# A change to a kernel

A Trainium2 kernel in raw Bass. Each change is traced through the code before it is run; then its result is given, and at the end why.

## The inputs

From the reference program:

~~~python
kernel_name = 'mk_gnn_preln_d4_gnn_r32_9c6296'
~~~

The reference program's inputs, by name, type and shape:

~~~text
x: float32 [3125, 128]
src: int32 [50000]
dst: int32 [50000]
edge_attr_16: float32 [50000, 16]
edge_attr_4: float32 [50000, 4]
edge_attr_8: float32 [50000, 8]
node_type_4: int32 [3125]
L1_gnn_W1: float32 [160, 128]
L1_gnn_b1: float32 [128]
L1_gnn_W2: float32 [128, 128]
L1_gnn_b2: float32 [128]
L2_gnn_W_l: float32 [128, 128]
L2_gnn_b_l: float32 [128]
L2_gnn_W_r: float32 [128, 128]
L2_gnn_b_r: float32 [128]
L2_gnn_att: float32 [4, 32]
L2_gnn_bias: float32 [128]
L3_gnn_W_up_s: float32 [32, 32]
L3_gnn_W_up_v: float32 [32, 32]
L3_gnn_W_r1: float32 [8, 8]
L3_gnn_W_r2: float32 [8, 128]
L3_gnn_W_dn_s: float32 [64, 64]
L3_gnn_W_dn_v: float32 [64, 32]
L3_gnn_W_sk_s: float32 [4, 32, 64]
L3_gnn_W_sk_v: float32 [4, 32, 32]
~~~

## The kernel

This version passes the check below. Parts that the changes do not touch are left out, as marked.

~~~python
from contextlib import ExitStack
import concourse.bass as bass
from concourse import mybir
F32 = mybir.dt.float32
BF16 = mybir.dt.bfloat16
I32 = mybir.dt.int32
F32R = mybir.dt.float32r
ALU = mybir.AluOpType
ACT = mybir.ActivationFunctionType
AX = mybir.AxisListType.X
P = 128
NODES, D = 3125, 128
# ... lines 13 to 15 left out
NT = -(-EDGES // P)
NV = NT + NBLK - 1
VB = 5
NB = NV // VB
# ... lines 20 to 25 left out
LAST = ((NB - 1) % DEPTH, (NB - 1) // DEPTH)
VG = -(-NV // P)
VW = VG * P
# ... lines 29 to 36 left out
FIRST = 5
# ... lines 38 to 46 left out
SUBS = NPAD // SUBW
# ... lines 48 to 51 left out
SBLK = -(-SLOTS // PER_BLK)
OBLK = SBLK - NBLK
NVA = NT + SUBS - 1
AV = 7
AB = -(-NVA // AV)
GA = -(-(NVA + 1) // P)
# ... lines 58 to 61 left out
RING = 3
# ... lines 63 to 66 left out
NSRC = 448
# ... lines 68 to 76 left out
assert GRP * NSRC >= NODES and all((s * 73 + 36) >> 11 == s * SUBW // NSRC for s in range(SUBS))
assert NB * VB == NV and (NB - PEEL) % DEPTH == 0 and AV <= BANKS - 1 and AB * AV < GA * P and SLOTS % 2 == 0 and NVA == NT + SUBS - 1 and SPAN * P <= 4096 and SUBS % PER_BLK == 0 and OBLK == 2 and OVER < P
def gnn_program(nc, x, edge_ids, last_dst, edge_attrs, species, w1a, w1b, b1, w2, row_params, wlr, wup,
                wr1, wr2, wdn_a, wdn_b, wsk, out):
    ctx = ExitStack()
    with ctx:
# ... lines 83 to 102 left out
        with nc.sbuf_tensor("ALL_R", [P, ALL_W], F32R) as ALL_R:
# ... lines 104 to 109 left out
        with nc.sbuf_tensor("HOT_R", [P, 2 * VB * NSRC], F32R) as HOT_R:
# ... lines 111 to 113 left out
        EI = place("EI", [P, 5, VW])
# ... lines 115 to 127 left out
        block_words = sb("block_words", [1, NB], I32)
# ... lines 129 to 132 left out
        iota_h = sb("iota_h", [P, NSRC + P], mybir.dt.int16)
# ... lines 134 to 160 left out
        def view(t, offset, dims, parts=P, dt=None):
            t, at = t if isinstance(t, tuple) else (t, 0)
            width = 1
            for n in t.shape[1:]:
                width *= n
            return bass.AP(t, offset + at, [[width, parts]] + [list(d) for d in dims])
        def adj(slot):
            return lambda c, m: exact((RX, slot * ABLK + c * m), [[1, m]])
        def first_adj(b):
            at = b % RING * P if b < NBLK else (RING + b - NBLK) * P
            return lambda c, m: exact((RX, c * WIDE + at), [[1, m]])
        H0 = view(HB, 0, [[HW, NBLK], [1, HW]])
        HIGH0_AT = 2 * VB * NSRC
# ... lines 174 to 184 left out
        def sel_tile(m):
            return EI, m % SEL_RING * P
        def exact(at, dims, parts=P):
            tensor, offset = at
            name = [n for n, u in (("HB", HB), ("RX", RX), ("SCR", SCR), ("AT", AT), ("EI", EI), ("G", G), ("begins", begins)) if u is tensor][0]
# ... lines 190 to 197 left out
        KS = view(OH, 0, [[NVA + 1, 2], [1, NVA + 1]])
        WORD_AT = RING * ABLK
# ... lines 200 to 206 left out
        WIDE = (RING * PER_BLK + OVER) * SUBW
        KEY_AT = 22 * (NV + 1)
        assert NBLK * WIDE <= SIZES["RX"][1] + NPAD + 1280 and ROWS * (NV + 1) - KEY_AT >= 16 * KEYS // 2
        assert all((m * 171 >> 12) == m // (RING * PER_BLK) for m in range(SUBS))
# ... lines 211 to 225 left out
        holds, used = [None] * RING, [-1] * RING
        for i in range(LAYERS):
            nodes = list(range(NBLK)) if i % 2 else list(range(NBLK - 1, -1, -1))
            for b in list(range(NBLK, SBLK)) + nodes:
                n = len(STEPS)
                fetch, last = 0, -1
                if n < FIRST:
                    STEPS.append((i, b, None, 0, -1))
                    continue
                if b not in holds:
                    r = min(range(RING), key=lambda q: used[q])
                    last, holds[r] = max(used[r], FIRST - 1), b
# ... lines 238 to 243 left out
        stored = lambda r: len(range(r, SBLK, RING))
        SPREAD = FULL - FIRST
        BATCH_OF = [list(range(NB * (n - FIRST) // SPREAD, NB * (n + 1 - FIRST) // SPREAD)) if FIRST <= n < FULL else [] for n in range(N_STEP)]
        assert sum(BATCH_OF, []) == list(range(NB))
# ... lines 248 to 258 left out
        assert 2 * NSRC + LA <= 1280
# ... lines 260 to 274 left out
        def fill_copy(f):
            g, j = FILLS[f]
            n = 1 if j == 1 else 4
            if j < 2:
                w = P
                dst = view(EI, 4 * j * VW + g * P, [[VW, n], [1, w]])
# ... lines 281 to 285 left out
        def hot_src(p, q):
            return HOT_R[:, (p * VB + q) * NSRC:(p * VB + q + 1) * NSRC]
# ... lines 288 to 376 left out
        assert SKIP_STEP * (NBLK + 1) < NB - DEPTH
# ... lines 378 to 384 left out
        def s(name):
            if name not in S:
                S[name] = sem(name)
            return S[name]
        block = ctx.enter_context(nc.Block())
        def batches(eng, body):
            for k in range(NB):
                body(k, k % DEPTH, k // DEPTH)
        uses = lambda p: (NB - 1 - p) // DEPTH + 1
# ... lines 394 to 410 left out
        def _(sp):
# ... lines 412 to 418 left out
            sp.dma_start(rowi[:, 2 * NT:2 * NT + VW], block_of_visit.rearrange("g v -> (g v)").rearrange("(o n) -> o n", o=1)).then_inc(s("blocks_in"), 16)
# ... lines 420 to 433 left out
            for b in range(SBLK):
                copied = sp.value_load(store_words[0:1, b:b + 1], min_val=PER_BLK // 2, max_val=SLOTS // 2) if b < NBLK else SLOTS // 2
                sp.wait_ge(s("pair_copied"), copied)
                at = b % RING * P if b < NBLK else (RING + b - NBLK) * P
                m = ROWS_OF[b]
                sp.dma_start(adjacency[b][:, 0:NBLK * m].rearrange("p (c n) -> p c n", c=NBLK), wide(at, m).bitcast(F32)).then_inc(s(f"block_moved{b % RING}"), 16)
            for r in range(RING):
                sp.wait_ge(s(f"block_moved{r}"), 16 * stored(r))
            sp.wait_ge(s("vectors_moved"), 16)
            for n, (i, b, slot, fetch, last) in enumerate(STEPS):
                if n == 2 * SBLK + RING + 1:
                    sp.wait_ge(s("block_updated"), 2 * NBLK)
                    sp.dma_start(view(AT, (SH + 1) * (NV + 1), [[1, 3 * (NV + 1)]]), vector_rows).then_inc(s("vectors_moved"), 16)
                if fetch:
                    sp.wait_ge(s("block_summed"), last + 1)
                    m = NBLK * ROWS_OF[b]
                    sp.dma_start(exact((RX, slot * ABLK), [[1, m]]).bitcast(F32), adjacency[b][:, 0:m]).then_inc(s(f"block_moved{slot}"), 16)
# ... lines 451 to 457 left out
            sp.wait_ge(s("attrs_summed"), NB)
            sp.dma_start(view(AT, SPECIES_AT + NPAD + SPECIES * OUTW, [[1, VW]], 1).bitcast(I32),
                         block_of_visit.rearrange("g v -> (g v)").rearrange("(o n) -> o n", o=1)).then_inc(s("blocks_in"), 16)
            for i in range(2):
                src = XL
                for c in range(CHUNKS):
                    sp.wait_ge(s("table_ready"), CHUNKS * i + c + 1)
                    sp.dma_start(tables[i][c * CB * P:(c + 1) * CB * P, :].rearrange("(b p) d -> p b d", p=P),
                                 src[:, c * CB:(c + 1) * CB]).then_inc(s("table_written"), 16)
                if i == 0:
                    sp.wait_ge(s("attrs_summed"), NB)
                    sp.dma_start(view(AT, SPECIES_AT, [[1, NPAD]]).bitcast(I32), species.partition_broadcast(P)).then_inc(s("species_loaded"), 16)
                    sp.dma_start(view(AT, SKIP_AT, [[1, SPECIES * OUTW]]), wsk).then_inc(s("species_loaded"), 16)
                    sp.dma_start(radial, radial_rows.rearrange("v (a e) -> (v a) e", e=P)[0:RG * P, :].rearrange("(g p) e -> p g e", p=P)).then_inc(s("radial_loaded"), 16)
                    sp.wait_ge(s("radial_zeroed"), 1)
                    for j in range(VPG):
                        sp.dma_start(wr1_s[8 * j:8 * j + 8, 8 * j:8 * j + 8], wr1.rearrange("(a q) c -> a q c", q=VB)[:, 0, 0:8]).then_inc(s("radial_loaded"), 16)
                    for k in range(NS + DEPTH):
                        if k < NS:
                            if k >= DEPTH:
                                sp.wait_ge(s("z_hot"), k - DEPTH + 1)
                            w = SIZE[k] * P
                            sp.dma_start(near(k % DEPTH)[:, 0:w], dst_in_block[k * SB * P:k * SB * P + w].partition_broadcast(P)).then_inc(s(f"near_in{k % DEPTH}"), 16)
                        if k >= DEPTH:
                            n = k - DEPTH
                            slot, w = n % ROWS_RING, SIZE[n] * D
                            sp.wait_ge(s(f"score_gathered{slot}"), 16 * SB * (n // ROWS_RING) + 16 * SIZE[n])
                            sp.dma_start(gathered_rows[:, n * SB * D:n * SB * D + w], score_rows(slot).rearrange("p a b -> p (a b)")[:, 0:w]).then_inc(s(f"rows_stored{slot}"), 16)
                            for j in sums_at(n + 2):
                                load_rows(j)
                        if k == SP_HIDDEN:
                            sp.wait_ge(s("radial_hidden_ready"), RG // 2)
                            sp.dma_start(radial_hidden.rearrange("(g p) e -> p g e", p=P), radial).then_inc(s("hidden_stored"), 16)
                    for k in range(NS + 2, N_STEPS):
                        for j in sums_at(k):
                            load_rows(j)
                    for i in range(ROWS_RING):
                        sp.wait_ge(s(f"rows_stored{i}"), 16 * len(range(i, NS, ROWS_RING)))
                    sp.wait_ge(s("hidden_stored"), 16)
                if i == 1:
                    def load_hidden(k, p, m):
                        if late(k, DEPTH):
                            sp.wait_ge(s("conv_weights_made"), k - DEPTH + 1)
                        sp.dma_start(bc(SCR, CH_AT + p * P, [[1, P]], 8 * VB),
                                     radial_hidden[bass.ds(k * 8 * VB, 8 * VB), :]).then_inc(s(f"hidden_back{p}"), 16)
                    batches(sp, load_hidden)
            for piece_no, (b0, b1) in enumerate(END_PARTS):
                b1 = min(b1, NBLK - 1)
                sp.wait_ge(s("result_ready"), piece_no + 1)
                sp.dma_start(out[b0 * P:b1 * P, :].rearrange("(b p) d -> p b d", p=P), X[:, b0:b1, :]).then_inc(s("out_written"), 16)
            sp.dma_start(out[(NBLK - 1) * P:NODES, :], X[0:NODES - (NBLK - 1) * P, NBLK - 1, :]).then_inc(s("out_written"), 16)
            sp.wait_ge(s("out_written"), 16 * (len(END_PARTS) + 1))
            sp.wait_ge(s("table_written"), written(2))
        @block.gpsimd
        def _(pool):
            pool.memset(X[:, NBLK - 1, :], 0.0).then_inc(s("constants_made"), 1)
            pool.iota(iota_i[:], pattern=[[1, P]], base=0, channel_multiplier=0).then_inc(s("constants_made"), 1)
            pool.iota(tvi[:], pattern=[[P, VG]], base=0, channel_multiplier=1).then_inc(s("constants_made"), 1)
            pool.iota(stvi[:], pattern=[[P, GA]], base=0, channel_multiplier=1).then_inc(s("constants_made"), 1)
            pool.iota(rowi[:, NT:2 * NT], pattern=[[1, NT]], base=0, channel_multiplier=0).then_inc(s("constants_made"), 1)
            pool.memset(ident[:], 0.0).then_inc(s("constants_made"), 1)
            pool.memset(ones_row[:], 1.0).then_inc(s("constants_made"), 1)
            pool.memset(AT[:, 16:17, :], 1.0).then_inc(s("constants_made"), 1)
            pool.iota(iota_h[:, 0:NSRC], pattern=[[1, NSRC]], base=1, channel_multiplier=0).then_inc(s("constants_made"), 1)
            pool.iota(iota_h[:, NSRC:NSRC + P], pattern=[[1, P]], base=0, channel_multiplier=0).then_inc(s("constants_made"), 1)
            pool.memset(zeros_b[:], 0.0).then_inc(s("constants_made"), 1)
            pool.wait_ge(s("constants_made"), 6)
            pool.affine_select(out=ident[:], in_=ident[:], compare_op=ALU.not_equal, fill=1.0, base=0,
                               pattern=[[-1, P]], channel_multiplier=1).then_inc(s("constants_made"), 1)
            pool.wait_ge(s("pairs_found"), 1)
            for g in range(GA):
                at = bass.IndirectOffsetOnAxis(ap=stvi[:, g:g + 1], axis=0)
                pool.indirect_dma_start(built_ids(g), None, edge_ids, at).then_inc(s("built_ids_in"), 16)
            pool.wait_ge(s("tiles_found"), 1)
            for g in range(VG):
                at = bass.IndirectOffsetOnAxis(ap=tvi[:, g:g + 1], axis=0)
                pool.indirect_dma_start(id_rows(g), None, edge_ids, at).then_inc(s("ids_in"), 16)
            for g in range(VG):
                at = bass.IndirectOffsetOnAxis(ap=tvi[:, g:g + 1], axis=0)
                if g >= 2:
                    pool.wait_ge(s("fill_turned"), 5 * (g - 1))
                    pool.wait_ge(s(f"radial_rows_stored{g % 2}"), 16 * (g // 2))
# ... lines 540 to 545 stand in the diff
                if k >= ROWS_RING:
                    pool.wait_ge(s("z_read"), k - ROWS_RING + 1)
                    pool.wait_ge(s(f"rows_stored{i}"), 16 * m)
                for q in range(SIZE[k]):
                    v = SB * k + q
                    pool.indirect_dma_start(score_rows(i)[:, q], None, tables[0],
                                            bass.IndirectOffsetOnAxis(ap=src_idx[:, v:v + 1], axis=0)).then_inc(s(f"score_gathered{i}"), 16)
            pool.wait_ge(s("species_loaded"), 32)
            pool.tensor_copy(view(AT, SPECIES_AT, [[1, NPAD]]), view(AT, SPECIES_AT, [[1, NPAD]]).bitcast(I32)).then_inc(s("species_ready"), 1)
            for i, name in ((1, "conv"),):
                pool.wait_ge(s("table_written"), written(i + 1))
                def gather(k, p, m):
                    if late(k, DEPTH):
                        pool.wait_ge(s("messages_ready"), k - DEPTH + 1)
                    for q in range(VB):
                        pool.indirect_dma_start(G[:, p, q, :], None, tables[i],
                                                bass.IndirectOffsetOnAxis(ap=src_idx[:, VB * k + q:VB * k + q + 1], axis=0)
                                                ).then_inc(s(f"{name}_gathered{p}"), 16)
                batches(pool, gather)
        @block.scalar
        def _(act):
            load_all(act)
            def deviation(n):
                act.wait_ge(s("var_ready"), n + 1)
                act.activation(small[:, 4, :], small[:, 3, :], ACT.Sqrt).then_inc(s("std_ready"), 1)
            def norm_part(n):
                to = H0[:, :, 0:D] if n == 0 else H
                if n:
                    deviation(n)
                act.wait_ge(s("norm_scales"), n + 1)
                for b in range(4 * ACT_GROUPS):
                    ins = act.activation(to[:, b, :], X[:, b, :], ACT.Relu, bias=small[:, 2, b:b + 1], scale=small[:, 5, b:b + 1])
                    if b % 4 == 3:
                        ins.then_inc(s("normed_act"), 1)
            def copy_fills(first, last):
                for f in range(first, last):
                    act.wait_ge(s("fill_turned"), f + 1)
                    dst, src = fill_copy(f)
                    act.copy(dst, src).then_inc(s("fill_copied_act"), 1)
            act.wait_ge(s("constants_made"), 11)
            copy_fills(0, KINDS_AT)
            for g in range(GA):
                w = min(P, NVA + 1 - g * P)
                act.wait_ge(s("keys_turned"), g + 1)
                act.copy(KS[:, :, g * P:g * P + w], PS[:, key_bank(g), 0:2 * P].rearrange("p (j v) -> p j v", j=2)[:, :, 0:w]).then_inc(s("keys_copied"), 1)
            copy_fills(KINDS_AT, LAST_ATTRS)
            deviation(0)
            copy_fills(LAST_ATTRS, N_FILL)
            act.wait_ge(s("fill_copied_act"), N_FILL)
            zeros2 = view(zeros_b, 0, [[0, 2], [1, KEYS]])
            for j in range(BANKS // 2):
                act.copy(banks(j), zeros2).then_inc(s("banks_zeroed"), 2)
            norm_part(0)
            def copy_means(g):
                w = min(4, NBLK - 4 * g) * P
                act.wait_ge(s("means_turned"), g + 1)
                act.copy(view(SCR, g * 512, [[1, w]], 32), PS[0:32, 4 + g % 2, 0:w]).then_inc(s("mt_ready"), 1)
            def copy_picked(g):
                act.wait_ge(s("mt_ready"), 7 + g)
                act.wait_ge(s("src_means_picked"), g + 2)
                act.copy(view(SCR, g * NSRC, [[1, NSRC]], 16), PS[0:16, 6 + g % 2, 0:NSRC]).then_inc(s("mt_ready"), 1)
            def dst_hot(k):
                p = k % 2
                if k >= 2:
                    act.wait_ge(s("attrs_summed"), k - 1)
                act.copy(attr_parts(p)[:, :, 0:16], view(AT, VB * k, [[1, VB], [NV + 1, 16]]))
                for q in range(VB):
                    ins = act.activation(OHD(p)[:, q], iota[:], ACT.Abs, bias=view(EI, 3 * VW + VB * k + q, [[1, 1]]), scale=-1.0)
                ins = act.activation(hot_src(p, VB - 1), iota_h[:, 0:NSRC], ACT.Abs, bias=view(EI, 2 * VW + VB * k + VB - 1, [[1, 1]]), scale=-1.0)
                ins.then_inc(s("dst_hot"), 1)
                act.wait_ge(s("dst_hot"), 2 * k + 1)
                act.activation(hot_src(p, VB - 1), hot_src(p, VB - 1), ACT.Relu, bias=1.0, scale=-1.0)
                act.activation(OHD(p), OHD(p), ACT.Relu, bias=1.0, scale=-1.0).then_inc(s("dst_hot"), 1)
            def copy_low(n):
                i, b = STEPS[n][0:2]
                w = HW if i == 0 else D
                act.wait_ge(s("block_summed"), n + 1)
# ... lines 623 to 625 left out
            def select_over(n):
                i, b = STEPS[n][0:2]
                u = n - OBLK * (i + 1)
                if u >= 2:
                    act.wait_ge(s("block_summed"), (u - 2) // NBLK * SBLK + OBLK + (u - 2) % NBLK + 1)
# ... lines 631 to 636 left out
            for j in range(SLOTS // 2):
                word = act.value_load(pair_words[0:1, j:j + 1], min_val=0, max_val=(RING * PER_BLK + OVER) << 16)
                act.wait_ge(s("visit_built"), (word & 1023) + 1)
                b = 2 * j // PER_BLK
                if 2 * j % PER_BLK == 0 and RING <= b < NBLK:
                    act.wait_ge(s(f"block_moved{b % RING}"), 16 * (b // RING))
# ... lines 643 to 650 left out
            for n in range(N_STEP):
                if n + 1 < N_STEP:
                    if STEPS[n + 1][1] < NBLK:
                        select_over(n + 1)
                    if n + 1 == FIRST:
                        for r in range(RING):
                            act.wait_ge(s(f"block_moved{r}"), 16 * stored(r))
                        act.wait_ge(s("block_summed"), FIRST)
# ... lines 659 to 674 left out
            def sum_one_hot(j):
# ... lines 676 to 679 left out
                for q in range(n):
                    ins = act.activation(hot[:, q], iota[:], ACT.Abs, bias=view(EI, 3 * VW + v + q, [[1, 1]]), scale=-1.0)
# ... lines 682 to 722 left out
            def weights_and_hot(k, p):
# ... lines 724 to 727 left out
                for q in range(VB):
                    ins = act.activation(OH[:, p, q, :], iota[:], ACT.Abs, bias=view(EI, 3 * VW + VB * k + q, [[1, 1]]), scale=-1.0)
# ... lines 730 to 738 left out
            weights_and_hot(NB - 1, LAST[0])
# ... lines 740 to 754 left out
        def _(dve):
# ... lines 756 to 815 left out
            dve.tensor_tensor(begun, view(jumps, 0, [[0, 2], [1, OVER]]), view(bv, 0, [[1, 2], [0, OVER]]), ALU.is_equal)
# ... lines 817 to 825 left out
            done(dve.scalar_tensor_tensor(turn, turn, -float(RING * PER_BLK), stv[:, 2, 0:2], ALU.mult, ALU.add))
            done(dve.tensor_tensor(stv[:, 3, 0:2], stv[:, 1, 0:2], turn, ALU.subtract))
            done(dve.tensor_scalar(stv[:, 3, 0:2], stv[:, 3, 0:2], float(RING * PER_BLK - 1), None, ALU.add))
# ... lines 829 to 846 left out
            dve.tensor_scalar(stv[:, 2, 0:2], stv[:, 2, 0:2], float(NVA), None, ALU.min).then_inc(s("merge_found"), 1)
# ... lines 848 to 890 left out
            for g in range(GA):
                dve.scalar_tensor_tensor(key_rows(g)[:, 0:P], view(HB, (2 * GA + g) * P, [[1, P]]), stv[:, 3, g:g + 1], view(HB, g * P, [[1, P]]),
                                         ALU.is_equal, ALU.mult).then_inc(s("keys_ready"), 1)
# ... lines 894 to 896 left out
            done(dve.tensor_copy(block_words[:], view(begins, B0, [[VB, NB]], 1).bitcast(I32)))
            for q in range(1, VB):
                done(dve.tensor_scalar(rowi[:, 0:NB], view(begins, B0 + q, [[VB, NB]], 1).bitcast(I32), 5 * q, None, ALU.logical_shift_left))
                done(dve.tensor_tensor(block_words[:], block_words[:], rowi[:, 0:NB], ALU.bitwise_or))
# ... lines 901 to 917 left out
            dve.tensor_scalar(st[2], vc, -float(NSRC), 1.0, ALU.mult, ALU.add)
            done(dve.scalar_tensor_tensor(vc, vb, -64.0, vc, ALU.mult, ALU.add))
            dve.tensor_tensor(st[2], st[2], st[0], ALU.add)
            dve.tensor_scalar(st[1], vc, 64.0, None, ALU.add)
            dve.tensor_scalar(invalid_neg[:], vb, 1.0, BIG, ALU.subtract, ALU.mult)
            done(dve.tensor_tensor(va, id_part(1), id_part(2), ALU.not_equal))
            dve.tensor_tensor(st[4], va, vb, ALU.mult).then_inc(s("kinds_ready"), 1)
            dve.wait_ge(s("kinds_ready"), 1)
            dve.wait_ge(s("x_loaded"), 32)
            norm(0)
            dve.wait_ge(s("fill_copied_act"), N_FILL)
            dve.tensor_copy(src_idx[:], EI[:, 0, 0:NV + 1]).then_inc(s("idx_made"), 1)
            dve.wait_ge(s("constants_made"), 8)
            def one_hot(dst, kind, k):
                return dve.tensor_tensor(dst, view(iota, 0, [[0, VB], [1, P]]), view(EI, kind * VW + VB * k, [[1, VB], [0, P]]), ALU.is_equal)
            dve.wait_ge(s("constants_made"), 10)
            dve.wait_ge(s("keys_copied"), GA)
            for i in range(2):
                dve.wait_ge(s(f"radial_rows_stored{i}"), 32)
            for v in range(NVA):
                if v >= HOTS:
                    dve.wait_ge(s("visit_built"), v - HOTS + 1)
                dve.tensor_scalar(src_hot(v), iota_h[:, NSRC:NSRC + P], KS[:, 1, v:v + 1], None, ALU.is_equal)
                dve.tensor_scalar(key_hot(v), iota_h[:, 0:KEYS], KS[:, 0, v:v + 1], None, ALU.is_equal).then_inc(s("visit_hot"), 1)
            dve.wait_ge(s("normed_act"), ACT_GROUPS)
            sixteenth, rest, over_rows = stv[:, 7, 0:2], stv[:, 5, 1:2], stv[:, 6, 0:2]
            over_sub = view(SCR, HIGH0_AT, [[1, OVER]])
            in_slot = view(SCR, HIGH0_AT + 16, [[OVER, 2], [1, OVER]])
            done(dve.tensor_tensor(over_sub, jumps[:], iota[:, 1:1 + OVER], ALU.subtract))
            done(dve.tensor_scalar(rest, stv[:, 5, 0:1], -float(SUBW), bv[:, 0:1], ALU.mult, ALU.add))
            done(dve.tensor_scalar(sixteenth, iota[:, 0:2], float(PER_BLK), stv[:, 5, 0:1], ALU.mult, ALU.add))
            done(dve.tensor_tensor(in_slot, view(iota, 0, [[0, 2], [1, OVER]]), per_part(7, 2, OVER), ALU.is_equal))
            done(dve.tensor_tensor(in_slot, in_slot, view(SCR, HIGH0_AT, [[0, 2], [1, OVER]]), ALU.mult))
            done(dve.tensor_reduce(over_rows, in_slot, AX, ALU.add))
            done(dve.tensor_scalar(over_rows, over_rows, float(SUBW), rest, ALU.mult, ALU.add))
            for j in range(OBLK):
                done(dve.tensor_scalar(node_of_row[:, j], iota[:, 0:NBLK], -float(P), over_rows[:, j:j + 1], ALU.mult, ALU.add))
            high0, low0 = exact((SCR, HIGH0_AT), [[D, NBLK], [1, D]]), exact((HB, 0), [[HW, NBLK], [1, D]])
            dve.memset(exact((SCR, HIGH0_AT + NBLK * D), [[1, 2]]).bitcast(F32), 0.0)
            dve.memset(exact((HB, D), [[HW, NBLK], [1, HW - D]]).bitcast(F32), 1.0)
            for j in range(OBLK):
                dve.memset(exact(over_sums(j), [[1, 2 * HW]]).bitcast(F32), 0.0)
            dve.tensor_copy(high0, H0[:, :, 0:D])
            done(dve.tensor_tensor(X[:], X[:], H0[:, :, 0:D], ALU.add))
            done(dve.tensor_tensor(low0, H0[:, :, 0:D], high0.bitcast(F32), ALU.subtract))
            dve.memset(small[:, 7, :], 0.0).then_inc(s("sage_ready"), 1)
            dve.wait_ge(s("pair_copied"), SLOTS // 2)
            dve.memset(PS[:, 2, :], 0.0)
            dve.memset(PS[:, 4:8, :], 0.0).then_inc(s("sums_zeroed"), 1)
            dve.wait_ge(s("visit_built"), NVA)
            def attr_batch(k):
                p = k % 2
                if k >= 2:
                    dve.wait_ge(s("attrs_summed"), k - 1)
                attrs = lambda n: view(AT, VB * k, [[1, VB], [NV + 1, n]])
                member = view(G, GROUP_AT, [[GRP, VB], [1, GRP], [0, SA]])
                part16 = lambda j: attr_parts(p)[:, :, j * 16:(j + 1) * 16]
                left = view(G, LEFT_AT, [[16, VB], [1, 16]])
                half = lambda at: view(G, at, [[SA, VB], [1, SA]])
                by_group = lambda at: view(G, at, [[SA, VB], [0, GRP], [1, SA]])
                into = lambda j: grouped(p, j).rearrange("p (v g a) -> p v g a", v=VB, g=GRP)
                def src_hot_of(q):
                    return dve.tensor_scalar(hot_src(p, q), iota_h[:, 0:NSRC], view(EI, 2 * VW + VB * k + q, [[1, 1]]), None, ALU.is_equal)
                dve.tensor_tensor(view(G, GROUP_AT, [[GRP, VB], [1, GRP]]), view(iota, 0, [[0, VB], [1, GRP]]),
                                  view(EI, VW + VB * k, [[1, VB], [0, GRP]]), ALU.is_equal)
                split = mark(dve.tensor_scalar(half(HIGH_AT).bitcast(I32), attrs(SA).bitcast(I32), 12, 12, ALU.logical_shift_right,
                                               ALU.logical_shift_left))
                src_hot_of(0)
                dve.wait_ge(s("dve_step"), split)
                split = mark(dve.tensor_tensor(half(LOW_AT), attrs(SA), half(HIGH_AT), ALU.subtract))
                dve.tensor_tensor(into(0), member, by_group(HIGH_AT), ALU.mult)
                dve.wait_ge(s("dst_hot"), 2 * k + 1)
                left_made = mark(dve.tensor_tensor(left, attrs(16), part16(0), ALU.subtract))
                src_hot_of(1)
                dve.wait_ge(s("dve_step"), left_made)
                left_made = mark(dve.tensor_copy(part16(1), left))
# ... lines 994 to 1001 stand in the diff
                i, b = STEPS[n][0:2]
                w = HW if i == 0 else D
                m = ROWS_OF[b]
                tensor, at = over_sums(b - NBLK)
                lower = low_sums[0:m, n % 2, :]
                dve.wait_ge(s("low_copied"), n + 1)
                if i == 0:
                    dve.tensor_copy(exact((tensor, at + D), [[1, HW - D]], m), lower[:, D:HW])
                dve.tensor_tensor(scratch[0:m], PS[0:m, n % 2, w:w + D], lower[:, 0:D], ALU.add).then_inc(s("sums_split"), 1)
                dve.wait_ge(s("sums_split"), n + 1)
                done(dve.tensor_copy(exact((tensor, at), [[1, D]], m), scratch[0:m]))
                dve.tensor_tensor(exact((tensor, at + w), [[1, D]], m), scratch[0:m], exact((tensor, at), [[1, D]], m).bitcast(F32),
                                  ALU.subtract).then_inc(s("over_split"), 1)
                dve.wait_ge(s("over_split"), OBLK * i + b - NBLK + 1)
            def update_node(n):
                i, b = STEPS[n][0:2]
                w = HW if i == 0 else D
                u = n - OBLK * (i + 1)
                p = i % 2
                lower = low_sums[:, n % 2, :]
                degree = inv_deg[:, 1, b:b + 1]
                dve.wait_ge(s("low_copied"), n + 1)
                if i == 0:
                    done(dve.tensor_scalar(small[:, 1, b:b + 1], lower[:, D:D + 1], 1.0, None, ALU.max))
                    dve.tensor_scalar(no_edges[:, b:b + 1], lower[:, D:D + 1], 0.5, None, ALU.is_lt)
                    done(dve.reciprocal(degree, small[:, 1, b:b + 1]))
                dve.tensor_tensor(scratch, PS[:, n % 2, w:w + D], lower[:, 0:D], ALU.add).then_inc(s("sums_split"), 1)
                dve.wait_ge(s("sums_split"), n + 1)
                done(dve.scalar_tensor_tensor(scratch, scratch, degree, part(high(p, b)), ALU.mult, ALU.add))
                done(dve.tensor_tensor(scratch, scratch, part(low(p, b)), ALU.add))
                if i < LAYERS - 1:
                    split = mark(dve.tensor_copy(exact(high(1 - p, b), [[1, D]]), scratch))
                added = dve.scalar_tensor_tensor(X[:, b, :], scratch, 1.0 / (1.0 + i), X[:, b, :], ALU.mult, ALU.add)
                if i < LAYERS - 1:
                    added = mark(added)
                    dve.wait_ge(s("dve_step"), split)
                    dve.tensor_tensor(exact(low(1 - p, b), [[1, D]]), scratch, part(high(1 - p, b)), ALU.subtract).then_inc(s("block_updated"), 1)
                    dve.wait_ge(s("dve_step"), added)
                else:
                    added.then_inc(s("block_updated"), 1)
                dve.wait_ge(s("block_updated"), u + 1)
                if i == LAYERS - 1:
                    done(dve.bn_stats(node_stats(1, b), X[:, b, :]))
            def attr_means():
                dve.wait_ge(s("attrs_summed"), NB)
                by_dst = view(PS, 4 * 512, [[DSLOT, NBLK], [16, 3], [1, 16]])
                dve.tensor_copy(view(SUMS, 0, [[1, NSRC]], LA), PS[0:LA, 2, 0:NSRC])
                done(dve.tensor_scalar(view(SUMS, NSRC, [[1, NSRC]], LA), PS[0:LA, 2, 0:NSRC], 1.0, None, ALU.max))
                done(dve.reciprocal(view(SUMS, NSRC, [[1, NSRC]], LA), view(SUMS, NSRC, [[1, NSRC]], LA)))
                dve.tensor_copy(view(SUMS, 2 * NSRC, [[SA, GRP], [1, SA]], LA), view(ident, SA - 1, [[SA, GRP], [0, SA]], LA)).then_inc(s("means_ready"), 1)
                done(dve.memset(means[:], 0.0))
                done(dve.tensor_copy(means[:, :, 16:32], by_dst[:, :, 0, :]))
                done(dve.tensor_tensor(means[:, :, 16:32], means[:, :, 16:32], by_dst[:, :, 1, :], ALU.add))
                done(dve.tensor_tensor(means[:, :, 16:32], means[:, :, 16:32], by_dst[:, :, 2, :], ALU.add))
                dve.tensor_tensor(means[:, :, 16:32], means[:, :, 16:32], view(inv_deg, NBLK, [[1, NBLK], [0, 16]]), ALU.mult).then_inc(s("means_ready"), 1)
            dve.wait_ge(s("vectors_moved"), 16)
            for n in range(N_STEP):
                if n + 1 < N_STEP:
                    if n + 1 == FIRST:
                        for r in range(RING):
                            dve.wait_ge(s(f"block_moved{r}"), 16 * stored(r))
                        dve.wait_ge(s("block_summed"), FIRST)
                    for k in BATCH_OF[n + 1]:
                        attr_batch(k)
                if STEPS[n][1] < NBLK:
                    update_node(n)
                else:
                    split_sums(n)
                if n == FULL:
                    attr_means()
                if n == FULL + 2:
                    dve.wait_ge(s("src_means_picked"), 1)
                    src_sums = view(SUMS, 0, [[1, NSRC]], LA)
                    dve.tensor_tensor(src_sums, src_sums, PS[0:LA, 2, 0:NSRC], ALU.mult).then_inc(s("means_ready"), 1)
            norm(1)
# ... lines 1077 to 1112 left out
            def hot_by_dst(k):
# ... lines 1114 to 1117 left out
                dve.tensor_scalar(view(OH, k % DEPTH * VB * P, [[1, w]]), near(k % DEPTH)[:, 0:w], tv[:, 0, 0:1], None, ALU.is_equal).then_inc(s("z_hot"), 1)
# ... lines 1119 to 1158 left out
            def join_ends():
# ... lines 1160 to 1165 left out
                for b in range(1, len(GROUPS)):
                    ins = dve.tensor_scalar(view(AT, KEEP_AT + b, [[1, 1]]), PS[:, 2, STARTS[b]:STARTS[b] + 1], tv[:, 0, 0:1], None, ALU.is_equal)
# ... lines 1168 to 1179 left out
            def pack_words():
# ... lines 1181 to 1183 left out
                shifted = view(AT, at + VW, [[1, NS]], 1).bitcast(I32)
# ... lines 1185 to 1246 left out
            def place_maxima(i):
# ... lines 1248 to 1259 left out
                dve.tensor_tensor(m, m, view(EI, 4 * VW + v0, [[1, n], [0, HEADS]]), ALU.mult).then_inc(s("maxima_placed"), 1)
# ... lines 1261 to 1341 left out
            def by_species(g):
                w = min(2, NBLK - 2 * g) * P
                for kind in range(SPECIES):
                    ins = dve.scalar_tensor_tensor(view(AT, HM_AT + (g % 2 * SPECIES + kind) * 2 * P, [[1, w]]),
                                                   view(AT, SPECIES_AT + g * 2 * P, [[1, w]]), float(kind),
                                                   view(HT, g * 2 * P, [[1, w]]), ALU.is_equal, ALU.mult)
# ... lines 1348 to 1366 left out
            def message(k, p, m):
# ... lines 1368 to 1395 left out
                if k + 1 < NB:
# ... lines 1397 to 1403 left out
            for q, at_adds in enumerate([where_to_add(NB - 1)] * VB):
                add_up(NB, q, *at_adds)
# ... lines 1406 to 1420 left out
                    done(ins)
                    dve.tensor_tensor(X[:, b0:b1, 0:32], X[:, b0:b1, 0:32], at(0, [[1, 32]]), ALU.add)
                    xv = view(X, b0 * D + 32, [[D, b1 - b0], [3, 32], [1, 3]])
                    dve.tensor_tensor(xv, xv, at(64, [[1, 32], [32, 3]]), ALU.add).then_inc(s("result_ready"), 1)
        @block.tensor
        def _(pe):
            def turn_h(n):
                for b in range(NBLK):
                    if b % 4 == 0:
                        if n == 0 and b >= 12:
                            pe.wait_ge(s("ht_ready"), b // 4 - 2)
                        if b < 4 * ACT_GROUPS:
                            pe.wait_ge(s("normed_act"), ACT_GROUPS * (n + 1) + b // 4 + 1)
                        elif b == 4 * ACT_GROUPS:
                            pe.wait_ge(s("normed_dve"), n + 2)
                    ins = pe.transpose(PS[:, turn_bank(n, b // 4), (b % 4) * P:(b % 4 + 1) * P], H[:, b, :], ident[:])
                    if b % 4 == 3 or b == NBLK - 1:
                        ins.then_inc(s("h_turned"), 1)
            pe.wait_ge(s("constants_made"), 8)
            pe.wait_ge(s("merge_ready"), 1)
            pe.matmul(PS[:, 2, 0:NT], ones_row[:], last_of_tile, start=True, stop=True)
            pe.matmul(PS[:, 3, 0:NT], ones_row[:], sub_of_tile, start=True, stop=True).then_inc(s("merge_spread"), 1)
            pe.wait_ge(s("ends_ready"), 1)
            pe.matmul(PS[:, 0, 0:NT], ones_row[:], rowf[:, 0:NT], start=True, stop=True).then_inc(s("ends_spread"), 1)
            pe.wait_ge(s("merge_found"), 1)
            pe.wait_ge(s("constants_made"), 12)
            for g in range(GA):
                row = PS[0:1, 3, g * P:(g + 1) * P] if g < 4 else PS[0:1, 1, 3 * P:4 * P]
                pe.matmul(row, stv[:, 4, g:g + 1], ident[:], start=True, stop=True)
            for g in range(2):
                ins = pe.matmul(PS[0:1, 1, (g + 1) * P:(g + 2) * P], stv[:, 2, g:g + 1], ident[:], start=True, stop=True)
                ins = pe.matmul(PS[0:1, 2, g * P:(g + 1) * P], stv[:, 6, g:g + 1], ident[:], start=True, stop=True)
            ins.then_inc(s("merge_turned"), 1)
            pe.wait_ge(s("blocks_ready"), 1)
            pe.transpose(PS[0:4, 1, 0:P], tv[:, 4, :], ident[:]).then_inc(s("blocks_in_psum"), 1)
            pe.wait_ge(s("blocks_turned"), 1)
            def turn_fills(first, last):
                for f in range(first, last):
                    g, j = FILLS[f]
                    if j == 2:
                        pe.wait_ge(s(f"attrs_in{g % 2}"), 16 * (g // 2 + 1))
                    if f == KINDS_AT:
                        pe.wait_ge(s("kinds_ready"), 1)
                        pe.wait_ge(s("keys_copied"), GA)
                    if nth(f) >= 4:
                        last = max(i for i in range(f) if fill_bank(i) == fill_bank(f))
                        pe.wait_ge(s("fill_copied_act"), last + 1)
                    n = 4 if j != 1 else 1
                    for i in range(n):
                        if j < 2:
                            src = view(RX, (5 * g + 4 * j + i) * P, [[1, P]])
                        else:
                            src = view(SCR, (g % 2) * N_ATTR * P + (4 * (j - 2) + i) * P, [[1, P]])
                        ins = pe.transpose(PS[:, fill_bank(f), i * P:(i + 1) * P], src, ident[:])
                    ins.then_inc(s("fill_turned"), 1)
            turn_fills(0, KINDS_AT)
            pe.wait_ge(s("words_made"), 1)
            for g in range(GA):
                pe.wait_ge(s("keys_ready"), g + 1)
                if g >= 4:
                    pe.wait_ge(s("keys_copied"), g - 3)
                for j in range(2):
                    ins = pe.transpose(PS[:, key_bank(g), j * P:(j + 1) * P], key_rows(g)[:, j * P:(j + 1) * P], ident[:])
                ins.then_inc(s("keys_turned"), 1)
            turn_fills(KINDS_AT, N_FILL)
            for k in range(AB):
                _, words = nc.values_load_multi_w_load_instructions(bank_words[0:1, k * BANK_W:(k + 1) * BANK_W], engines=[mybir.EngineType.PE], min_val=0, max_val=(BANKS - 1) * 512,
                                                                    skip_runtime_bounds_check_because="a masked and shifted bank number, or the count of a slot")
                pe.wait_ge(s("banks_zeroed"), words[AV] & 255)
                for q in range(min(AV, NVA - AV * k)):
                    v = AV * k + q
                    pe.wait_ge(s("visit_hot"), v + 1)
                    pe.matmul(PSF[:, bass.ds(words[q], KEYS)], src_hot(v), key_hot(v), start=False, stop=False,
                              skip_group_check=True).then_inc(s("visit_built"), 1)
            def attr_sums(k):
                p = k % 2
# ... lines 1497 to 1502 stand in the diff
                                  start=False, stop=False, skip_group_check=True)
                for q in range(VB):
                    b = (word >> (5 * q)) & 31
                    ins = pe.matmul(PSF[:, bass.ds(b * DSLOT + 4 * 512, 48)], OHD(p)[:, q], attr_parts(p)[:, q],
                                    start=False, stop=False, skip_group_check=True)
                ins.then_inc(s("attrs_summed"), 1)
            def turn_means(g):
                w = min(4, NBLK - 4 * g)
                if g >= 2:
                    pe.wait_ge(s("mt_ready"), g - 1)
                for b in range(w):
                    ins = pe.transpose(PS[0:32, 4 + g % 2, b * P:(b + 1) * P], means[:, 4 * g + b, :], ident[:])
                ins.then_inc(s("means_turned"), 1)
            def pick_means(g):
                if g == 0:
                    pe.wait_ge(s("means_ready"), 3)
                if g >= 2:
                    pe.wait_ge(s("mt_ready"), 7 + g - 1)
                pe.matmul(PS[0:16, 6 + g % 2, 0:NSRC], ident[0:LA, g * SA:g * SA + 16], view(SUMS, 0, [[1, NSRC]], LA),
                          start=True, stop=True).then_inc(s("src_means_picked"), 1)
            pe.wait_ge(s("pair_copied"), SLOTS // 2)
            pe.wait_ge(s("sage_ready"), 1)
            for n, (i, b, slot, fetch, last) in enumerate(STEPS):
                if fetch:
                    pe.wait_ge(s(f"block_moved{slot}"), 16 * (stored(slot) + fetch))
                if n >= 2:
                    pe.wait_ge(s("sums_split"), n - 1)
                w = HW if i == 0 else D
                m = ROWS_OF[b]
                node = b < NBLK
                order = range(NBLK - 1, -1, -1) if i % 2 else range(NBLK)
                for j, c in enumerate(order):
                    if i and n % SBLK == 0 and j in (0, NBLK - 2):
                        pe.wait_ge(s("block_updated"), NBLK * i - (2 if j == 0 else 0))
                    ins = pe.matmul(PS[0:m, n % 2, 0:2 * w], (adj(slot) if slot is not None else first_adj(b))(c, m), both(i % 2, c, w), start=j == 0, stop=j == NBLK - 1 and not node)
                if node:
                    u = n - OBLK * (i + 1)
                    pe.wait_ge(s("over_split"), OBLK * (i + 1))
                    pe.wait_ge(s("sel_made"), 2 * OBLK * (u + 1))
                    for j in range(OBLK):
                        ins = pe.matmul(PS[:, n % 2, 0:2 * w], exact(sel_tile(OBLK * u + j), [[1, P]]), exact(over_sums(j), [[1, 2 * w]]),
                                        start=False, stop=j == OBLK - 1)
                ins.then_inc(s("block_summed"), 1)
                if n == FIRST:
                    pe.wait_ge(s("sums_zeroed"), 1)
                for k in BATCH_OF[n]:
                    attr_sums(k)
                if n == FULL + 1:
                    pe.wait_ge(s("means_ready"), 1)
                    pe.matmul(PS[0:LA, 2, 0:NSRC], view(SUMS, 2 * NSRC, [[1, LA]], LA), view(SUMS, NSRC, [[1, NSRC]], LA),
                              start=True, stop=True).then_inc(s("src_means_picked"), 1)
                    pe.wait_ge(s("means_ready"), 2)
                for g in range(7):
                    if n == FULL + 1 + (g + 1) // 3:
                        turn_means(g)
                    if n == FULL + 4 + (g + 1) // 3:
                        pick_means(g)
            pe.wait_ge(s("mt_ready"), 7 + GRP)
            pe.wait_ge(s("weights_loaded"), W_ALL)
            def hidden_of_means(g):
                w = min(4, NBLK - 4 * g) * P
                pe.matmul(PS[:, 2 + g % 5, 0:w], w1b_s[:], view(SCR, g * 512, [[1, w]], 32), start=True, stop=False)
            for g in range(5):
                hidden_of_means(g)
            turn_h(0)
            for g in range(7):
                w = min(4, NBLK - 4 * g) * P
                if g >= 5:
                    pe.wait_ge(s("hidden_biased"), g - 4)
                    hidden_of_means(g)
                pe.wait_ge(s("ht_ready"), g + 1)
                pe.matmul(PS[:, 2 + g % 5, 0:w], w1a_s[:], HTF[:, g * 512:g * 512 + w], start=False, stop=True).then_inc(s("hidden_made"), 1)
            for g in range(7):
                w = min(4, NBLK - 4 * g)
                pe.wait_ge(s("hidden_ready"), g + 1)
                if g >= 2:
# ... lines 1579 to 1592 left out
            def spread_ends():
# ... lines 1594 to 1597 left out
                for i in range(2):
                    ins = pe.matmul(PS[:, 2 + i, 0:NV], ones_row[:], view(EI, (3 + i) * VW, [[1, NV]], 1), start=True, stop=True)
# ... lines 1600 to 1724 left out
            sums(NB - 2, before(*LAST)[0])
            sums(NB - 1, LAST[0])
# ... lines 1727 to 1795 left out
~~~

## The check

Each version is built for the chip and then run in the instruction-level simulator with its race detector on. The run must end, and the outputs must be finite and agree with the reference within bounds. A version can fail by a data race, a semaphore race, a deadlock, NaN or inf, wrong values, a read of memory that it has not written, or a refusal by the build. The simulator fills memory that was never written with NaN and refuses most reads of bytes that still belong to an earlier tile.

## Change 1, to the kernel above

~~~diff
--- before.py
+++ after.py
@@ -540,6 +540,13 @@
                 pool.indirect_dma_start(view(SCR, (g % 2) * N_ATTR * P, [[1, N_ATTR * P]]), None, edge_attrs, at).then_inc(s(f"attrs_in{g % 2}"), 16)
             pool.memset(wr1_s[:], 0.0).then_inc(s("radial_zeroed"), 1)
             pool.wait_ge(s("idx_made"), 1)
+            for r in range(RING):
+                pool.wait_ge(s(f"block_moved{r}"), 16 * stored(r))
+            pool.wait_ge(s("block_summed"), FIRST)
+            for k in range(NB):
+                if k >= 2:
+                    pool.wait_ge(s("attrs_summed"), k - 1)
+                pool.tensor_scalar(hot_src(k % 2, 3), iota_h[:, 0:NSRC], view(EI, 2 * VW + VB * k + 3, [[1, 1]]), None, ALU.is_equal).then_inc(s("src_hot_pool2"), 1)
             pool.wait_ge(s("table_written"), written(1))
             for k in range(NS):
                 i, m = k % ROWS_RING, k // ROWS_RING
@@ -994,8 +1001,7 @@
                 dve.tensor_tensor(into(1), member, by_group(LOW_AT), ALU.mult)
                 dve.wait_ge(s("dve_step"), left_made)
                 left_made = mark(dve.tensor_tensor(left, left, part16(1), ALU.subtract))
-                for q in (2, 3):
-                    src_hot_of(q)
+                src_hot_of(2)
                 dve.wait_ge(s("dve_step"), left_made)
                 dve.tensor_copy(part16(2), left).then_inc(s("attrs_hot"), 1)
             def split_sums(n):
@@ -1497,6 +1503,7 @@
                 word = pe.value_load(block_words[0:1, k:k + 1])
                 pe.wait_ge(s("attrs_hot"), k + 1)
                 pe.wait_ge(s("dst_hot"), 2 * k + 2)
+                pe.wait_ge(s("src_hot_pool2"), k + 1)
                 for q in range(VB):
                     for j in range(PARTS_L):
                         pe.matmul(PS[0:LA, 2, 0:NSRC], grouped(p, j)[:, q * LA:(q + 1) * LA], hot_src(p, q),
~~~

### Trace

1. The diff, in order.
 - Pool hunk: after `idx_made`, adds waits on `block_moved0..2` and `block_summed`, then NB passes. Each waits on `attrs_summed` when k >= 2 and runs a `tensor_scalar` into `hot_src(k % 2, 3)`, reading `iota_h` and an EI plane 2 column, with one increment of `src_hot_pool2`.
 - DVE hunk: `for q in (2, 3)` becomes `src_hot_of(2)`.
 - PE hunk: `attr_sums` gains `pe.wait_ge(s("src_hot_pool2"), k + 1)`.

2. Coverage of the five tiles. DVE writes q=0 and q=1 in unchanged lines and q=2 now. ACT writes `hot_src(p, VB - 1)`, q=4. Pool writes q=3, columns (p*5+3)*448 to (p*5+4)*448: 1344..1792 for p=0 and 3584..4032 for p=1. These are within the width 4480 and touch no other writer's tile.

3. Value and operands. The removed DVE instruction used `view(EI, 2 * VW + VB * k + q, ...)`, `iota_h[:, 0:NSRC]` and `is_equal`. With q=3 the Pool one is the same: int16 input, `[P,1]` scalar, 0/1 into F32R. All operands are SBUF with 448 elements in and out, so GpSimd's lack of PSUM access is not touched. The instruction is elementwise, slower there but within its role.

4. Are the inputs written before the first Pool read? `iota_h` is made on Pool itself by the ninth and tenth constants, while Pool's own wait is only for 6. ACT does `act.wait_ge(s("constants_made"), 11)` before its fill copies, DVE waits `fill_copied_act` N_FILL before `idx_made`, and Pool waits `idx_made` 1. That chain orders the iotas and every ACT fill copy into EI. DVE and ACT already read plane 2 in the same form. Both inputs are covered.

5. Can the first HOT_R writes hit older data? `HIGH0_AT = 2 * VB * NSRC` within SCR suggests that HOT_R overlays the start of SCR; its address is in omitted lines. Attribute staging in SCR was read by the fill transposes, finished before `idx_made`. Adjacency spills and their DMAs are covered by `16 * stored(r)`, and the first five PE steps by `block_summed` >= 5. These are the waits DVE uses at `n + 1 == FIRST`.

6. DVE also waited `vectors_moved` 16, and Pool does not. PE at n=2 waits `sums_split` 1, which DVE raises only after `dve.wait_ge(s("vectors_moved"), 16)`. `block_summed` 5 therefore carries that order, along with `sage_ready`, `visit_built` NVA and `pair_copied`, which precede it on DVE or PE.

7. Reuse of slots. k=0 writes p=0 and k=1 writes p=1 with no further wait. k=2 waits `attrs_summed` 1, so PE has finished batch 0. k=10 waits 9, so batch 8 is done. k=NB-1 waits NB-2, so batch NB-3 of the same parity is done. PE reads batch k after `src_hot_pool2` >= k+1, incremented by the writing instruction itself. RAW and WAR both close.

8. Semaphores. `src_hot_pool2` has one incrementing engine and rises by 1 per completed tile; PE's waits are 1..NB. `block_moved` thresholds equal SP's own, reached before SP starts the fetches, so later increments do not make up for an earlier missing store. `attrs_summed` comes from PE alone.

9. Could Pool's new place stall somebody in a ring? Pool needs `block_summed` 5. PE's steps 0..4 have empty BATCH_OF, so they need no Pool tile. At n=5 PE needs `src_hot_pool2` 1, which Pool gives freely after those waits. For k=2 Pool needs batch 0 summed, which needs tiles already delivered. Index gathers and the `radial_zeroed` memset stay ahead of the loop. The next Pool action waits `table_written`, and SP prints `sp.wait_ge(s("attrs_summed"), NB)` before its table stores, so score gathers were never due earlier. No cycle forms.

10. Removed DVE work. `src_hot_of(3)` carried no mark and no wait. `left_made` is still waited before `part16(2)`, and the final copy still raises `attrs_hot` behind `src_hot_of(2)`. Batch counts are unchanged.

11. Later overwrites. `attr_means` waits `attrs_summed` NB, and later SCR copies follow `means_turned` or `src_means_picked`. PE's last batch waited for all Pool tiles, so Pool's writes and EI reads are finished by then. The selector ring's bound is in omitted lines, but DVE reads EI plane 1 in every batch, beyond plane 0 where the ring begins, and ACT and DVE read plane 2 during the same steps.

12. Weighing. No fault was found. The riskiest access is the first Pool write into HOT_R, closed by `pool.wait_ge(s("block_summed"), FIRST)` with the `block_moved` waits; reuse is closed by `attrs_summed` k-1. Residual risk is the builder's treatment of an F32R result on Pool and omitted layout lines. The version is expected to pass.

Verdict before the run: it passes the check (chance of passing: 88 in 100).

### Result

The version passed the check. It also gave the right result on a Trainium2 chip.

## Why change 1 passed

A near version read memory that it had not written, or went out of bounds:

~~~text
RuntimeError: Attempt to read data for sbuf tensor ALL_R (id: 7) accessed memory that's potentially conflicting with
  - HOT_R (line 110, 
~~~

From that version to this one:

~~~diff
--- before.py
+++ after.py
@@ -541,5 +541,7 @@
             pool.memset(wr1_s[:], 0.0).then_inc(s("radial_zeroed"), 1)
             pool.wait_ge(s("idx_made"), 1)
-            pool.wait_ge(s("visit_built"), NVA)
+            for r in range(RING):
+                pool.wait_ge(s(f"block_moved{r}"), 16 * stored(r))
+            pool.wait_ge(s("block_summed"), FIRST)
             for k in range(NB):
                 if k >= 2:
~~~

The break point is Pool's first write into `hot_src(0, 3)`. HOT_R shares bytes with ALL_R, and those bytes are still in use after the visit matmuls finish. The near version waited only `pool.wait_ge(s("visit_built"), NVA)`. That proves that PE has built the visits. It does not cover all of SP's `adjacency[b]` stores, which increment `block_moved`, or PE's first five STEPS, which read `first_adj(b)`. Its run stopped on a read of ALL_R that met HOT_R. The message is cut off and names no reader, so one of those reads is likely.

This version waits `16 * stored(r)` on each `block_moved{r}`, so the stores have landed, and `pool.wait_ge(s("block_summed"), FIRST)`, so steps 0 to 4 have finished. DVE takes the same waits before `attr_batch(0)`, which protected tile 3 when DVE wrote it. After that, `attrs_summed` >= k - 1 frees the same-parity slot and `src_hot_pool2` >= k + 1 guards PE's read. The deciding rule comes from the message together with the code: a writer moved to another engine needs every wait that freed the aliased bytes, directly or through a chain.

The trace in hindsight. The forecast was right. Steps 5 and 6 decided it: they named the stores and first five sums as the users to outwait, and showed that `block_summed` 5 carries DVE's `vectors_moved` wait through `sums_split` 1. Step 7's reuse count holds. 
Step 5's overlay "at the start of SCR" was inferred from `HIGH0_AT`, since the layout lines are left out; the message confirms only an overlap of HOT_R with ALL_R. Step 11's selector ring argument is also an inference from unseen bounds. The pass settles the doubt about an F32R result on Pool for the build, and the chip run gave the right result.

To carry over. When a write into an aliased buffer moves to another engine, list every wait that freed the aliased bytes and that the old engine had passed before its first write, including those for stores and earlier matmul reads, and check that the new engine meets each directly or through a chain.
